# A change to a kernel

A Trainium2 kernel in Tile for eight cores. Each change is traced through the code before it is run; then its result is given, and at the end why.

## The inputs

From the reference program:

~~~python
kernel_name = 'mk_conv_preact_d2_conv_nchw8_71512b'
_drawn_inputs = setup_float32
def setup_float32(seed: int = 0):
    np.random.seed(seed)
    _w = jnp.asarray
    def _rec_inputs():
        import jax
        import jax.numpy as jnp
        _gk = jax.random.key(0)
        x = -9.629e-05 + 1 * jax.random.normal(jax.random.fold_in(_gk, 1), (8, 8, 1024, 1024), jnp.float32)
        return x
    x = _rec_inputs()
    def _L0_conv_setup():
        import jax, jax.numpy as jnp
        import numpy as np
        import math
        B, C_IN, C_OUT = (32, 8, 8)
        H, W = (1024, 1024)
        KH, KW = (3, 3)
        STRIDE = 1
        PAD = 1
        key = jax.random.key(0)
        k1, k2, k3 = jax.random.split(key, 3)
        stdv = math.sqrt(1.0 / (C_IN * KH * KW))
        x = jax.random.normal(k1, (B, C_IN, H, W), dtype=jnp.float32)
        weight = jax.random.uniform(k2, (C_OUT, C_IN, KH, KW), dtype=jnp.float32, minval=-stdv, maxval=stdv)
        bias = jax.random.uniform(k3, (C_OUT,), dtype=jnp.float32, minval=-stdv, maxval=stdv)
        return {'input': x, 'weight': weight, 'bias': bias}
    _L0_conv_all = _L0_conv_setup()
    _L0_conv_in = {k: v for k, v in _L0_conv_all.items() if k in ('weight', 'bias', )}
    del _L0_conv_all
    def _L1_conv_setup():
        import jax, jax.numpy as jnp
        import numpy as np
        key = jax.random.key(0)
        k1, k2, k3 = jax.random.split(key, 3)
        x = jax.random.normal(k1, (16, 8, 1024, 1024), dtype=jnp.float32)
        weight = jax.random.normal(k2, (8, 8, 3, 3), dtype=jnp.float32) * 0.1
        bias = jax.random.normal(k3, (8,), dtype=jnp.float32) * 0.1
        return {'x': x, 'weight': weight, 'bias': bias}
    _L1_conv_all = _L1_conv_setup()
    _L1_conv_in = {k: v for k, v in _L1_conv_all.items() if k in ('weight', 'bias', )}
    del _L1_conv_all
    return {
        "x": x,
        "L0_conv_weight": _L0_conv_in["weight"],
        "L0_conv_bias": _L0_conv_in["bias"],
        "L1_conv_weight": _L1_conv_in["weight"],
        "L1_conv_bias": _L1_conv_in["bias"],
    }
def setup_float32(seed=0):
    import zlib
    import numpy as np
    out = dict(_drawn_inputs(seed))
    spreads = {}
    factors = {}
    for name, (base, spread) in spreads.items():
        noise = np.random.default_rng([zlib.crc32(name.encode()), seed]).standard_normal(out[name].shape)
        drawn = base * np.exp(spread * noise) if base else spread * noise
        out[name] = jnp.asarray(drawn.astype(out[name].dtype))
    for name, factor in factors.items():
        out[name] = (out[name] * factor).astype(out[name].dtype)
    return out
def setup_inputs():
    return {k: jnp.asarray(v).astype(jnp.bfloat16) for k, v in setup_float32(0).items()}
~~~

## The kernel

This version passes the check below.

~~~python
import numpy as np
import concourse.bass as bass
from concourse import mybir
from concourse.expressions import smax, smin
from concourse.libnrt import PhysicalAddress, get_dma_mask_from_physical, logical_to_physical_core_id
BF = mybir.dt.bfloat16
F32 = mybir.dt.float32
A = mybir.ActivationFunctionType
ALU = mybir.AluOpType
ET = mybir.EngineType
AX = mybir.AxisListType
NIMG = 8
NW = 7
NB = 13
ROWS = 146
C = 1024
CP = 1026
RING = 6
NORM = float(2 * 1024 * 1024)
ORDER = list(range(1, 12)) + [0, 12]
B12 = 136
PHYS = [[logical_to_physical_core_id(lg, nid, trn_type="TRN2") for lg in range(128)] for nid in range(2)]
def input_shard_spec():
    return {}
def _tables():
    p = np.arange(128)
    row, ch = p // 8, p % 8
    grp = ch // 2
    onehot = (grp[:, None] == np.arange(4)[None, :]).astype(np.float32)
    core = np.zeros((8, 128, 24), np.float32)
    for pid in range(8):
        w = pid - 1
        m = np.ones((128, 4), np.float32)
        if w == 0:
            m[row < 2, 0] = 0
            m[row < 1, 2] = 0
        if w == NW - 1:
            m[row >= 14, 1] = 0
            m[row == 13, 3] = 0
        core[pid, :, 0:4] = m
        core[pid, :, 4:8] = 1 - m
        if w >= 0:
            hi = 12 if w == NW - 1 else 10
            def own(idx, lo, up):
                j = row - idx
                return ((j >= lo) & (j < up)).astype(np.float32)[:, None] * onehot
            core[pid, :, 8:12] = own(2, 0, 12) * (12 * 1024 / NORM)
            core[pid, :, 12:16] = own(2, 8, hi) * (1024 / NORM)
            core[pid, :, 16:20] = own(1, 0, 12) / NORM
            core[pid, :, 20:24] = own(1, 8, hi) / NORM
    mask = np.zeros((128, 3, 14), np.float32)
    ident = np.zeros((128, 3, 112), np.float32)
    for kh in range(3):
        for o in range(14):
            mask[row - o == kh, kh, o] = 1
    for o in range(14):
        for c in range(8):
            ident[(row == o + 1) & (ch == c), 1, o * 8 + c] = 1
    shared = np.concatenate([mask.reshape(128, -1), ident.reshape(128, -1)], 1)
    sel = np.zeros((1, 4, 128), np.float32)
    for g in range(4):
        sel[0, g, grp == g] = 1
    rep = np.zeros((8, 128), np.float32)
    rep[ch, p] = 1
    return core, shared, sel, rep
def kernel(tc, ins, outs):
    nc = tc.nc
    x, out = ins["x"], outs[0]
    core_np, shared_np, sel_np, rep_np = _tables()
    d_core = nc.inline_tensor(core_np, name="d_core")
    d_shared = nc.inline_tensor(shared_np.astype(np.dtype(mybir.dt.np(BF))), name="d_shared")
    d_sel = nc.inline_tensor(sel_np, name="d_sel")
    d_rep = nc.inline_tensor(rep_np.astype(np.dtype(mybir.dt.np(BF))), name="d_rep")
    GROUPS = [list(range(8))]
    pid = nc.sync.partition_id()
    base = nc.sync.snap(smax(pid - 1, 0) * ROWS)
    from contextlib import ExitStack
    with ExitStack() as es:
        pool = es.enter_context(tc.sbuf_pool(name="big", bufs=1))
        small = es.enter_context(tc.sbuf_pool(name="small", bufs=2))
        psum = es.enter_context(tc.psum_pool(name="psum", bufs=3))
        psmall = es.enter_context(tc.psum_pool(name="psmall", bufs=2))
        es.enter_context(tc.manual_schedule(engines={ET.Pool, ET.SP}))
        X = [pool.tile([128, NB, CP], BF, name=f"x{q}") for q in range(2)]
        Y = [pool.tile([112, NB, CP], BF, name=f"y{q}") for q in range(2)]
        L = [pool.tile([96, NW, CP], BF, name=f"land{q}") for q in range(RING)]
        core = pool.tile([128, 24], F32, name="core")
        shared = pool.tile([128, 42 + 336], BF, name="shared")
        sel = pool.tile([1, 4, 128], F32, name="sel")
        rep = pool.tile([8, 128], BF, name="rep")
        wc = [pool.tile([8, 73], BF, name=f"wc{q}") for q in range(2)]
        T = [pool.tile([128, 3, 112], BF, name="T0"), pool.tile([128, 3, 96], BF, name="T1")]
        bvec = [pool.tile([128, 1], F32, name=f"bv{q}") for q in range(2)]
        eps = pool.tile([128, 1], F32, name="eps")
        junk = pool.tile([128, C], BF, name="junk")
        recv = [pool.tile([1, 8, 8], F32, name=f"recv{q}") for q in range(2)]
        dummy = pool.tile([128, 1], F32, name="dummy")
        nc.vector.memset(eps[:], 1e-5)
        nc.scalar.activation(dummy[:], eps[:], A.Sqrt)
        def load(i):
            xt = X[i % 2]
            xv = x[i].rearrange("c r w -> r c w")
            def go():
                for b in ORDER:
                    if b == 0:
                        nc.sync.dma_start(out=xt[16:128, 0, 1:1025], in_=xv[bass.ds(base, 14)])
                        nc.sync.dma_start(out=xt[0:16, 0, 1:1025], in_=xv[bass.ds(smax(base - 2, 0), 2)])
                    elif b == 12:
                        nc.sync.dma_start(out=xt[0:112, 12, 1:1025], in_=xv[bass.ds(base + (B12 - 2), 14)])
                        nc.sync.dma_start(out=xt[112:128, 12, 1:1025], in_=xv[bass.ds(smin(base + (B12 + 12), 1022), 2)])
                    else:
                        nc.sync.dma_start(out=xt[:, b, 1:1025], in_=xv[bass.ds(base + (12 * b - 2), 16)])
            if i < 2:
                go()
            else:
                with tc.If(pid > 0):
                    go()
        nc.scalar.dma_start(out=core[:], in_=d_core[bass.ds(nc.scalar.partition_id(), 1)].rearrange("a p f -> (a p) f"))
        nc.scalar.dma_start(out=shared[:], in_=d_shared[:])
        nc.scalar.dma_start(out=rep[:], in_=d_rep[:])
        for q, nm in enumerate(("L0", "L1")):
            with nc.allow_non_contiguous_dma(reason="tiny weights"):
                nc.scalar.dma_start(out=wc[q][:, 0:72].rearrange("i (k o) -> i k o", o=8), in_=ins[f"{nm}_conv_weight"][:].rearrange("o i kh kw -> i (kh kw) o"))
                nc.scalar.dma_start(out=wc[q][:, 72:73], in_=ins[f"{nm}_conv_bias"][:].unsqueeze(1))
        nc.scalar.dma_start(out=sel[:], in_=d_sel[:])
        load(0)
        load(1)
        masks = shared[:, 0:42].rearrange("p (k o) -> p k o", k=3)
        ident = shared[:, 42:378].rearrange("p (k m) -> p k m", k=3)
        for q in range(2):
            r = psmall.tile([128, 128], F32, name="r", tag="ps")
            no = 14 if q == 0 else 12
            nc.tensor.matmul(r[:, 0:73], lhsT=rep[:], rhs=wc[q][:], start=True, stop=True)
            nc.vector.tensor_copy(bvec[q][:], r[:, 72:73])
            t = T[q][:].rearrange("p k (o c) -> p k o c", c=8)
            tmp = small.tile([128, 3, no * 8], BF, name="tmp", tag="tmp", bufs=1)
            tv = tmp[:].rearrange("p k (o c) -> p k o c", c=8)
            for kh in range(3):
                mb = masks[:, kh, 0:no].unsqueeze(1).unsqueeze(3).to_broadcast([128, 3, no, 8])
                rb = r[:, kh * 24:kh * 24 + 24].rearrange("p (k c) -> p k c", k=3).unsqueeze(2).to_broadcast([128, 3, no, 8])
                for kw in range(3):
                    nc.vector.tensor_tensor((t if kh == 0 else tv)[:, kw], mb[:, kw], rb[:, kw], ALU.mult)
                if kh:
                    nc.vector.tensor_tensor(T[q][:], T[q][:], tmp[:], ALU.add)
        def stats_x(i):
            xt = X[i % 2]
            bn = small.tile([128, NB, 2, 6], F32, name="bn", tag="bn", bufs=1)
            for b in ORDER:
                for h in range(2):
                    nc.vector.bn_stats(bn[:, b, h, :], xt[:, b, 1 + 512 * h:513 + 512 * h])
            ag = small.tile([128, 2, 2], F32, name="ag", tag="ag")
            nc.vector.bn_aggr(ag[:, 0, :], bn[:, 0:12].rearrange("p a b s -> p (a b s)"))
            nc.vector.bn_aggr(ag[:, 1, :], bn[:, 12].rearrange("p b s -> p (b s)"))
            sq = small.tile([128, 2], F32, name="sq", tag="sq")
            nc.vector.tensor_tensor(sq[:], ag[:, :, 0], ag[:, :, 0], ALU.mult)
            nc.vector.tensor_tensor(ag[:, :, 1], ag[:, :, 1], sq[:], ALU.add)
            return ag
        nx = [0]
        def exchange(ag, k, q):
            g0 = 8 if q == 0 else 16
            pr = psmall.tile([128, 128], F32, name="pr", tag="ps")
            for s in range(2):
                nc.tensor.matmul(pr[0:1, 4 * s:4 * s + 4], lhsT=ag[0:k, 0, s:s + 1], rhs=core[0:k, g0:g0 + 4], start=True, stop=False)
                nc.tensor.matmul(pr[0:1, 4 * s:4 * s + 4], lhsT=ag[0:k, 1, s:s + 1], rhs=core[0:k, g0 + 4:g0 + 8], start=False, stop=True)
            mine = small.tile([1, 8], F32, name="mine", tag="mine")
            nc.vector.tensor_copy(mine[:], pr[0:1, 0:8])
            rv = recv[nx[0] % 2]
            nx[0] += 1
            with tc.collective(replica_groups=GROUPS, shared_outs=[rv[:]], sems=1, stream="st") as cc:
                inc = cc.remote_dma_broadcast_einops(rv[:], mine[:], remote_sem=cc.sems[0], repeat="R p f -> S p R f")
                cc.wait_inc(cc.sems[0], inc, acquire=[rv[:]])
            return rv
        def prep(rv, q, dst):
            kk, mm = (128, 112) if q == 0 else (112, 96)
            pb = psmall.tile([128, 128], F32, name="pb", tag="ps")
            rvv = rv[:].rearrange("p r (s g) -> p r s g", s=2)
            for g in range(4):
                nc.tensor.matmul(pb[:, 0:16], lhsT=sel[0:1, g, :], rhs=rvv[:, :, :, g], start=g == 0, stop=g == 3)
            st = small.tile([128, 8], F32, name="st", tag="st")
            nc.vector.tensor_reduce(out=st[:, 0:2], in_=pb[:, 0:16].rearrange("p (r s) -> p s r", s=2), axis=AX.X, op=ALU.add)
            nc.vector.scalar_tensor_tensor(out=st[:, 2:3], in0=st[:, 0:1], scalar=st[:, 0:1], in1=st[:, 1:2], op0=ALU.mult, op1=ALU.subtract)
            nc.vector.tensor_scalar(st[:, 2:3], st[:, 2:3], -1.0, 0.0, ALU.mult, ALU.max)
            nc.scalar.activation(st[:, 3:4], st[:, 2:3], A.Sqrt, bias=eps[:])
            hl = small.tile([128, 2], BF, name="hl", tag="hl")
            nc.vector.tensor_copy(hl[:, 0:1], st[:, 0:1])
            nc.vector.tensor_copy(dst[0:kk, :, 0:CP:CP - 1], hl[0:kk, 0:1].unsqueeze(2).to_broadcast([kk, NB, 2]))
            nc.vector.tensor_tensor(hl[:, 1:2], st[:, 0:1], hl[:, 0:1], ALU.subtract)
            nc.vector.reciprocal(st[:, 4:5], st[:, 3:4])
            w = small.tile([128, 3, 112], BF, name="w", tag="w")
            nc.vector.scalar_tensor_tensor(out=w[0:kk, :, 0:mm], in0=T[q][0:kk], scalar=st[0:kk, 4:5], in1=ident[0:kk, :, 0:mm], op0=ALU.mult, op1=ALU.add)
            nc.vector.tensor_tensor(st[:, 5:6], bvec[q][:], st[:, 0:1], ALU.add)
            nc.vector.tensor_scalar(st[:, 6:8], core[:, 4 + 2 * q:6 + 2 * q], hl[:, 0:1], None, ALU.mult)
            for j in range(6):
                kw, s = j // 2, j % 2
                nc.tensor.matmul(pb[0:mm, 32:33], lhsT=w[0:kk, kw, 0:mm], rhs=hl[0:kk, s:s + 1], start=j == 0, stop=j == 5)
            c = small.tile([112, 1], F32, name="c", tag="c")
            nc.vector.tensor_tensor(c[0:mm], st[0:mm, 5:6], pb[0:mm, 32:33], ALU.subtract)
            lo, up = (0, 16) if q == 0 else (0, 8)
            nc.vector.tensor_scalar(dst[lo:up, 0, :], dst[lo:up, 0, :], core[lo:up, 2 * q:2 * q + 1], st[lo:up, 6:7], ALU.mult, ALU.add)
            nc.vector.tensor_scalar(dst[96:kk, 12, :], dst[96:kk, 12, :], core[96:kk, 2 * q + 1:2 * q + 2], st[96:kk, 7:8], ALU.mult, ALU.add)
            return w, c
        def conv(w, b, src, q):
            kk, mm = (128, 112) if q == 0 else (112, 96)
            ps = psum.tile([128, C], F32, name="ps", tag="conv")
            for kw in range(3):
                for h in range(2):
                    nc.tensor.matmul(ps[0:mm, h * 512:h * 512 + 512], lhsT=w[0:kk, kw, 0:mm], rhs=src[0:kk, b, h * 512 + kw:h * 512 + kw + 512], start=kw == 0, stop=kw == 2)
            return ps
        def conv0(i, w, c):
            acc = small.tile([112, 2, NB], F32, name="acc", tag="acc")
            for b in ORDER:
                ps = conv(w, b, X[i % 2], 0)
                yb = Y[i % 2][:, b, 1:1025]
                nc.scalar.activation(yb, ps[0:112], A.Identity, bias=c[:], accum_out=acc[:, 0, b:b + 1])
                nc.vector.scalar_tensor_tensor(out=junk[0:112], in0=yb, scalar=1.0, in1=yb, op0=ALU.mult, op1=ALU.mult, accum_out=acc[:, 1, b:b + 1])
            ag = small.tile([112, 2, 2], F32, name="agy", tag="agy")
            nc.vector.tensor_reduce(out=ag[:, 0, :], in_=acc[:, :, 0:12], axis=AX.X, op=ALU.add)
            nc.vector.tensor_copy(ag[:, 1, :], acc[:, :, 12])
            return ag
        def conv1(i, w, c):
            for b in ORDER:
                ps = conv(w, b, Y[i % 2], 1)
                nc.scalar.activation(Y[i % 2][0:96, b, 1:1025], ps[0:96], A.Identity, bias=c[0:96])
        ns = [0]
        def step(i, b):
            k = ns[0]
            ns[0] += 1
            land = L[k % RING]
            plo, pup = (64, 96) if b == 12 else (0, 96)
            with tc.collective(replica_groups=GROUPS, shared_outs=[land[:]], sems=1, stream=f"s{k % 4}") as cc:
                rs = cc.sems[0]
                for arm in tc.SwitchCoreId([ET.Pool], n=256):
                    ph = PHYS[arm.node_id_4 & 1]
                    r = arm.logical % 8
                    root = arm.logical - r
                    tgt = PhysicalAddress.from_phys(ph[root])
                    if r == 0:
                        cc.wait_entry_barrier(synchronizes=[land[:]])
                        inc = sum(bin(get_dma_mask_from_physical(ph[root + s], ph[root])).count("1") for s in range(1, 8))
                        cc.wait_inc(rs, inc, acquire=[land[:]])
                    else:
                        m = get_dma_mask_from_physical(arm.pa.phys, tgt.phys)
                        cc.remote_dma(land[plo:pup, r - 1], Y[i % 2][plo:pup, b], remote_sem=rs, pid=tgt.pnc, routing_id=tgt.rid, dma_engine_mask=m)
            ov = out[i].rearrange("c r w -> r c w")
            with tc.If(pid == 0):
                for s in range(NW):
                    r0 = s * ROWS
                    if b == 12:
                        up = 96 if s == NW - 1 else 80
                        lo = r0 + B12 + 8
                    else:
                        up = 96
                        lo = r0 + 12 * b
                    nc.sync.dma_start(out=ov[lo:lo + (up - plo) // 8], in_=land[plo:up, s, 1:1025])
        w0, c0 = prep(exchange(stats_x(0), 128, 0), 0, X[0])
        agy = conv0(0, w0, c0)
        load(2)
        w1, c1 = prep(exchange(agy, 112, 1), 1, Y[0])
        for i in range(NIMG):
            conv1(i, w1, c1)
            if i + 1 < NIMG:
                agx = stats_x(i + 1)
            for j, b in enumerate(ORDER):
                if i + 1 < NIMG:
                    if j == (6 if i == 0 else 1):
                        w0, c0 = prep(exchange(agx, 128, 0), 0, X[(i + 1) % 2])
                    if j == 9:
                        agy = conv0(i + 1, w0, c0)
                        if i + 3 < NIMG:
                            load(i + 3)
                        w1n, c1n = prep(exchange(agy, 112, 1), 1, Y[(i + 1) % 2])
                step(i, b)
            if i + 1 < NIMG:
                w1, c1 = w1n, c1n
~~~

## The check

Each version is built for the chip and then run in the instruction-level simulator with its race detector on. The run must end, and the outputs must be finite and agree with the reference within bounds. A version can fail by a data race, a semaphore race, a deadlock, NaN or inf, wrong values, a read of memory that it has not written, or a refusal by the build. The simulator fills memory that was never written with NaN and refuses most reads of bytes that still belong to an earlier tile. Tile gives a tile its slot at its first write; tiles of one tag take their slots in the order in which the code first writes them, while other ready work may be reordered; a deadlock over slots is found when the kernel is built.

## Change 1, to the kernel above

~~~diff
--- before.py
+++ after.py
@@ -10,16 +10,43 @@
 ET = mybir.EngineType
 AX = mybir.AxisListType
 NIMG = 8
-NW = 7
-NB = 13
-ROWS = 146
 C = 1024
 CP = 1026
 RING = 6
 NORM = float(2 * 1024 * 1024)
-ORDER = list(range(1, 12)) + [0, 12]
-B12 = 136
 PHYS = [[logical_to_physical_core_id(lg, nid, trn_type="TRN2") for lg in range(128)] for nid in range(2)]
+GROUPS = [list(range(8))]
+class Geo:
+    def __init__(self, rows, nb, col):
+        self.rows, self.nb, self.col = rows, nb, col
+        self.off = 136 if rows == 146 else 116
+        self.own = 8 if rows == 146 else 4
+        self.order = list(range(1, nb - 1)) + [0, nb - 1]
+        ng = rows // 16
+        self.groups = []
+        for g in [*range(1, ng), 0]:
+            self.groups.append((16 * g, 16, self.pieces(16 * g, 16)))
+        if rows % 16:
+            self.groups.append((16 * ng, 4, self.pieces(16 * ng, 4)))
+        else:
+            self.groups.append(self.groups.pop(ng - 2))
+        pos = {b: k for k, b in enumerate(self.order)}
+        self.ready = [max(pos[b] for b, *_ in ps) for _, _, ps in self.groups]
+    def pieces(self, r0, n):
+        out, r = [], r0
+        while r < r0 + n:
+            last = r >= 12 * (self.nb - 1)
+            b = self.nb - 1 if last else r // 12
+            j = r - self.off if last else r % 12
+            k = min(12 - j, r0 + n - r)
+            out.append((b, j, k, r - r0))
+            r += k
+        return out
+G8 = Geo(128, 11, 24)
+G7 = Geo(146, 13, 0)
+ACTPOS = (1, 3, 6, 8)
+def geo(i):
+    return G8 if i < 2 else G7
 def input_shard_spec():
     return {}
 def _tables():
@@ -27,27 +54,31 @@
     row, ch = p // 8, p % 8
     grp = ch // 2
     onehot = (grp[:, None] == np.arange(4)[None, :]).astype(np.float32)
-    core = np.zeros((8, 128, 24), np.float32)
+    core = np.zeros((8, 128, 56), np.float32)
+    def own(idx, lo, up):
+        j = row - idx
+        return ((j >= lo) & (j < up)).astype(np.float32)[:, None] * onehot
     for pid in range(8):
-        w = pid - 1
-        m = np.ones((128, 4), np.float32)
-        if w == 0:
-            m[row < 2, 0] = 0
-            m[row < 1, 2] = 0
-        if w == NW - 1:
-            m[row >= 14, 1] = 0
-            m[row == 13, 3] = 0
-        core[pid, :, 0:4] = m
-        core[pid, :, 4:8] = 1 - m
-        if w >= 0:
-            hi = 12 if w == NW - 1 else 10
-            def own(idx, lo, up):
-                j = row - idx
-                return ((j >= lo) & (j < up)).astype(np.float32)[:, None] * onehot
-            core[pid, :, 8:12] = own(2, 0, 12) * (12 * 1024 / NORM)
-            core[pid, :, 12:16] = own(2, 8, hi) * (1024 / NORM)
-            core[pid, :, 16:20] = own(1, 0, 12) / NORM
-            core[pid, :, 20:24] = own(1, 8, hi) / NORM
+        for g, w, last in ((G7, pid - 1, 6), (G8, pid, 7)):
+            o = g.col
+            m = np.ones((128, 4), np.float32)
+            if w == 0:
+                m[row < 2, 0] = 0
+                m[row < 1, 2] = 0
+            if w == last:
+                m[row >= 14, 1] = 0
+                m[row == 13, 3] = 0
+            core[pid, :, o:o + 4] = m
+            core[pid, :, o + 4:o + 8] = 1 - m
+            if w < 0:
+                continue
+            hi = 12 if g is G8 or w == last else 10
+            core[pid, :, o + 8:o + 12] = own(2, 0, 12) * ((g.nb - 1) * 1024 / NORM)
+            core[pid, :, o + 12:o + 16] = own(2, g.own, hi) * (1024 / NORM)
+            core[pid, :, o + 16:o + 20] = own(1, 0, 12) / NORM
+            core[pid, :, o + 20:o + 24] = own(1, g.own, hi) / NORM
+        core[pid, :, 48:52] = own(2, 0, 12) / NORM
+        core[pid, :, 52:56] = own(2, 0, 12) * ((G8.nb - 1 - len(ACTPOS)) * 1024 / NORM)
     mask = np.zeros((128, 3, 14), np.float32)
     ident = np.zeros((128, 3, 112), np.float32)
     for kh in range(3):
@@ -57,9 +88,8 @@
         for c in range(8):
             ident[(row == o + 1) & (ch == c), 1, o * 8 + c] = 1
     shared = np.concatenate([mask.reshape(128, -1), ident.reshape(128, -1)], 1)
-    sel = np.zeros((1, 4, 128), np.float32)
-    for g in range(4):
-        sel[0, g, grp == g] = 1
+    sel = np.zeros((4, 128), np.float32)
+    sel[grp, p] = 1
     rep = np.zeros((8, 128), np.float32)
     rep[ch, p] = 1
     return core, shared, sel, rep
@@ -67,47 +97,61 @@
     nc = tc.nc
     x, out = ins["x"], outs[0]
     core_np, shared_np, sel_np, rep_np = _tables()
+    bf = np.dtype(mybir.dt.np(BF))
     d_core = nc.inline_tensor(core_np, name="d_core")
-    d_shared = nc.inline_tensor(shared_np.astype(np.dtype(mybir.dt.np(BF))), name="d_shared")
+    d_shared = nc.inline_tensor(shared_np.astype(bf), name="d_shared")
     d_sel = nc.inline_tensor(sel_np, name="d_sel")
-    d_rep = nc.inline_tensor(rep_np.astype(np.dtype(mybir.dt.np(BF))), name="d_rep")
-    GROUPS = [list(range(8))]
+    d_rep = nc.inline_tensor(rep_np.astype(bf), name="d_rep")
     pid = nc.sync.partition_id()
-    base = nc.sync.snap(smax(pid - 1, 0) * ROWS)
+    base7 = nc.sync.snap(smax(pid - 1, 0) * 146)
+    base8 = nc.sync.snap(pid * 128)
     from contextlib import ExitStack
     with ExitStack() as es:
         pool = es.enter_context(tc.sbuf_pool(name="big", bufs=1))
         small = es.enter_context(tc.sbuf_pool(name="small", bufs=2))
         psum = es.enter_context(tc.psum_pool(name="psum", bufs=3))
         psmall = es.enter_context(tc.psum_pool(name="psmall", bufs=2))
-        es.enter_context(tc.manual_schedule(engines={ET.Pool, ET.SP}))
-        X = [pool.tile([128, NB, CP], BF, name=f"x{q}") for q in range(2)]
-        Y = [pool.tile([112, NB, CP], BF, name=f"y{q}") for q in range(2)]
-        L = [pool.tile([96, NW, CP], BF, name=f"land{q}") for q in range(RING)]
-        core = pool.tile([128, 24], F32, name="core")
+        es.enter_context(tc.manual_schedule(engines={ET.Pool, ET.SP, ET.PE, ET.Activation, ET.DVE}))
+        X = [pool.tile([128, 13, CP], BF, name=f"x{q}") for q in range(2)]
+        Y = [pool.tile([112, 13, CP], BF, name=f"y{q}") for q in range(2)]
+        L = [pool.tile([128, 7, CP], BF, name=f"land{q}") for q in range(RING)]
+        core = pool.tile([128, 56], F32, name="core")
         shared = pool.tile([128, 42 + 336], BF, name="shared")
-        sel = pool.tile([1, 4, 128], F32, name="sel")
+        sel = pool.tile([4, 128], F32, name="sel")
         rep = pool.tile([8, 128], BF, name="rep")
         wc = [pool.tile([8, 73], BF, name=f"wc{q}") for q in range(2)]
         T = [pool.tile([128, 3, 112], BF, name="T0"), pool.tile([128, 3, 96], BF, name="T1")]
-        bvec = [pool.tile([128, 1], F32, name=f"bv{q}") for q in range(2)]
+        rs_ = [pool.tile([128, 73], F32, name=f"rs{q}") for q in range(2)]
         eps = pool.tile([128, 1], F32, name="eps")
         junk = pool.tile([128, C], BF, name="junk")
-        recv = [pool.tile([1, 8, 8], F32, name=f"recv{q}") for q in range(2)]
+        junk2 = pool.tile([128, C], BF, name="junk2")
+        zero = pool.tile([128, 512], BF, name="zero")
+        recv = [pool.tile([4, 8, 2], F32, name=f"recv{q}") for q in range(2)]
         dummy = pool.tile([128, 1], F32, name="dummy")
         nc.vector.memset(eps[:], 1e-5)
+        nc.vector.memset(zero[:], 0.0)
+        nc.scalar.dma_start(out=shared[:], in_=d_shared[:])
+        nc.scalar.dma_start(out=rep[:], in_=d_rep[:])
+        for q, nm in enumerate(("L0", "L1")):
+            with nc.allow_non_contiguous_dma(reason="tiny weights"):
+                nc.scalar.dma_start(out=wc[q][:, 0:72].rearrange("i (k o) -> i k o", o=8), in_=ins[f"{nm}_conv_weight"][:].rearrange("o i kh kw -> i (kh kw) o"))
+                nc.scalar.dma_start(out=wc[q][:, 72:73], in_=ins[f"{nm}_conv_bias"][:].unsqueeze(1))
+        nc.scalar.dma_start(out=core[:], in_=d_core[bass.ds(nc.scalar.partition_id(), 1)].rearrange("a p f -> (a p) f"))
+        nc.scalar.dma_start(out=sel[:], in_=d_sel[:])
         nc.scalar.activation(dummy[:], eps[:], A.Sqrt)
         def load(i):
+            g = geo(i)
+            base = base8 if g is G8 else base7
             xt = X[i % 2]
             xv = x[i].rearrange("c r w -> r c w")
             def go():
-                for b in ORDER:
+                for b in g.order:
                     if b == 0:
                         nc.sync.dma_start(out=xt[16:128, 0, 1:1025], in_=xv[bass.ds(base, 14)])
                         nc.sync.dma_start(out=xt[0:16, 0, 1:1025], in_=xv[bass.ds(smax(base - 2, 0), 2)])
-                    elif b == 12:
-                        nc.sync.dma_start(out=xt[0:112, 12, 1:1025], in_=xv[bass.ds(base + (B12 - 2), 14)])
-                        nc.sync.dma_start(out=xt[112:128, 12, 1:1025], in_=xv[bass.ds(smin(base + (B12 + 12), 1022), 2)])
+                    elif b == g.nb - 1:
+                        nc.sync.dma_start(out=xt[0:112, b, 1:1025], in_=xv[bass.ds(base + (g.off - 2), 14)])
+                        nc.sync.dma_start(out=xt[112:128, b, 1:1025], in_=xv[bass.ds(smin(base + (g.off + 12), 1022), 2)])
                     else:
                         nc.sync.dma_start(out=xt[:, b, 1:1025], in_=xv[bass.ds(base + (12 * b - 2), 16)])
             if i < 2:
@@ -115,120 +159,137 @@
             else:
                 with tc.If(pid > 0):
                     go()
-        nc.scalar.dma_start(out=core[:], in_=d_core[bass.ds(nc.scalar.partition_id(), 1)].rearrange("a p f -> (a p) f"))
-        nc.scalar.dma_start(out=shared[:], in_=d_shared[:])
-        nc.scalar.dma_start(out=rep[:], in_=d_rep[:])
-        for q, nm in enumerate(("L0", "L1")):
-            with nc.allow_non_contiguous_dma(reason="tiny weights"):
-                nc.scalar.dma_start(out=wc[q][:, 0:72].rearrange("i (k o) -> i k o", o=8), in_=ins[f"{nm}_conv_weight"][:].rearrange("o i kh kw -> i (kh kw) o"))
-                nc.scalar.dma_start(out=wc[q][:, 72:73], in_=ins[f"{nm}_conv_bias"][:].unsqueeze(1))
-        nc.scalar.dma_start(out=sel[:], in_=d_sel[:])
         load(0)
         load(1)
         masks = shared[:, 0:42].rearrange("p (k o) -> p k o", k=3)
         ident = shared[:, 42:378].rearrange("p (k m) -> p k m", k=3)
-        for q in range(2):
+        def warm(n):
+            ps = psum.tile([128, C], F32, name="ps", tag="conv")
+            for _ in range(n):
+                nc.tensor.matmul(ps[:, 0:512], lhsT=zero[:, 0:128], rhs=zero[:], start=True, stop=True)
+        def spread(q):
             r = psmall.tile([128, 128], F32, name="r", tag="ps")
+            nc.tensor.matmul(r[:, 0:73], lhsT=rep[:], rhs=wc[q][:], start=True, stop=True)
+            nc.scalar.activation(rs_[q][:], r[:, 0:73], A.Identity)
+        def build(q):
             no = 14 if q == 0 else 12
-            nc.tensor.matmul(r[:, 0:73], lhsT=rep[:], rhs=wc[q][:], start=True, stop=True)
-            nc.vector.tensor_copy(bvec[q][:], r[:, 72:73])
             t = T[q][:].rearrange("p k (o c) -> p k o c", c=8)
             tmp = small.tile([128, 3, no * 8], BF, name="tmp", tag="tmp", bufs=1)
             tv = tmp[:].rearrange("p k (o c) -> p k o c", c=8)
             for kh in range(3):
-                mb = masks[:, kh, 0:no].unsqueeze(1).unsqueeze(3).to_broadcast([128, 3, no, 8])
-                rb = r[:, kh * 24:kh * 24 + 24].rearrange("p (k c) -> p k c", k=3).unsqueeze(2).to_broadcast([128, 3, no, 8])
+                mb = masks[:, kh, 0:no].unsqueeze(2).to_broadcast([128, no, 8])
                 for kw in range(3):
-                    nc.vector.tensor_tensor((t if kh == 0 else tv)[:, kw], mb[:, kw], rb[:, kw], ALU.mult)
+                    rb = rs_[q][:, kh * 24 + kw * 8:kh * 24 + kw * 8 + 8].unsqueeze(1).to_broadcast([128, no, 8])
+                    nc.gpsimd.tensor_tensor((t if kh == 0 else tv)[:, kw], mb, rb, ALU.mult)
                 if kh:
-                    nc.vector.tensor_tensor(T[q][:], T[q][:], tmp[:], ALU.add)
-        def stats_x(i):
-            xt = X[i % 2]
-            bn = small.tile([128, NB, 2, 6], F32, name="bn", tag="bn", bufs=1)
-            for b in ORDER:
-                for h in range(2):
-                    nc.vector.bn_stats(bn[:, b, h, :], xt[:, b, 1 + 512 * h:513 + 512 * h])
+                    nc.gpsimd.tensor_tensor(T[q][:], T[q][:], tmp[:], ALU.add)
+        def bn_new():
+            return small.tile([128, 13, 2, 6], F32, name="bn", tag="bn", bufs=2)
+        def bn_block(i, bn, b):
+            for h in range(2):
+                nc.vector.bn_stats(bn[:, b, h, :], X[i % 2][:, b, 1 + 512 * h:513 + 512 * h])
+        def bn_end(i, bn):
+            nb = geo(i).nb
             ag = small.tile([128, 2, 2], F32, name="ag", tag="ag")
-            nc.vector.bn_aggr(ag[:, 0, :], bn[:, 0:12].rearrange("p a b s -> p (a b s)"))
-            nc.vector.bn_aggr(ag[:, 1, :], bn[:, 12].rearrange("p b s -> p (b s)"))
+            nc.vector.bn_aggr(ag[:, 0, :], bn[:, 0:nb - 1].rearrange("p a b s -> p (a b s)"))
+            nc.vector.bn_aggr(ag[:, 1, :], bn[:, nb - 1].rearrange("p b s -> p (b s)"))
             sq = small.tile([128, 2], F32, name="sq", tag="sq")
             nc.vector.tensor_tensor(sq[:], ag[:, :, 0], ag[:, :, 0], ALU.mult)
             nc.vector.tensor_tensor(ag[:, :, 1], ag[:, :, 1], sq[:], ALU.add)
-            return ag
+            o = geo(i).col
+            return [(ag[:, 0, :], o + 8), (ag[:, 1, :], o + 12)]
         nx = [0]
-        def exchange(ag, k, q):
-            g0 = 8 if q == 0 else 16
+        def exchange(parts):
             pr = psmall.tile([128, 128], F32, name="pr", tag="ps")
-            for s in range(2):
-                nc.tensor.matmul(pr[0:1, 4 * s:4 * s + 4], lhsT=ag[0:k, 0, s:s + 1], rhs=core[0:k, g0:g0 + 4], start=True, stop=False)
-                nc.tensor.matmul(pr[0:1, 4 * s:4 * s + 4], lhsT=ag[0:k, 1, s:s + 1], rhs=core[0:k, g0 + 4:g0 + 8], start=False, stop=True)
-            mine = small.tile([1, 8], F32, name="mine", tag="mine")
-            nc.vector.tensor_copy(mine[:], pr[0:1, 0:8])
+            mine = small.tile([4, 2], F32, name="mine", tag="mine")
+            k = parts[0][0].shape[0]
+            for j, (ap, o) in enumerate(parts):
+                nc.tensor.matmul(pr[0:4, 0:2], lhsT=core[0:k, o:o + 4], rhs=ap, start=j == 0, stop=j == len(parts) - 1)
+            nc.vector.tensor_copy(mine[:], pr[0:4, 0:2])
+            return send_stats(mine)
+        def exchange_y(i, acc):
+            g = geo(i)
+            nb = g.nb
+            pr = psmall.tile([128, 128], F32, name="pr", tag="ps")
+            mine = small.tile([4, 2], F32, name="mine", tag="mine")
+            prv = pr[0:4, 0:2 * nb].rearrange("p (b s) -> p b s", s=2)
+            nc.tensor.matmul(prv[:, 0:nb - 1], lhsT=core[0:112, g.col + 16:g.col + 20], rhs=acc[:, 0:nb - 1, :], start=True, stop=True)
+            nc.tensor.matmul(prv[:, nb - 1], lhsT=core[0:112, g.col + 20:g.col + 24], rhs=acc[:, nb - 1, :], start=True, stop=True)
+            nc.vector.tensor_reduce(out=mine[:], in_=prv.rearrange("p b s -> p s b"), axis=AX.X, op=ALU.add)
+            return send_stats(mine)
+        def send_stats(mine):
             rv = recv[nx[0] % 2]
             nx[0] += 1
             with tc.collective(replica_groups=GROUPS, shared_outs=[rv[:]], sems=1, stream="st") as cc:
                 inc = cc.remote_dma_broadcast_einops(rv[:], mine[:], remote_sem=cc.sems[0], repeat="R p f -> S p R f")
                 cc.wait_inc(cc.sems[0], inc, acquire=[rv[:]])
             return rv
-        def prep(rv, q, dst):
+        def prep(i, rv, q):
+            g = geo(i)
             kk, mm = (128, 112) if q == 0 else (112, 96)
             pb = psmall.tile([128, 128], F32, name="pb", tag="ps")
-            rvv = rv[:].rearrange("p r (s g) -> p r s g", s=2)
-            for g in range(4):
-                nc.tensor.matmul(pb[:, 0:16], lhsT=sel[0:1, g, :], rhs=rvv[:, :, :, g], start=g == 0, stop=g == 3)
-            st = small.tile([128, 8], F32, name="st", tag="st")
+            nc.tensor.matmul(pb[:, 0:16], lhsT=sel[:], rhs=rv[:].rearrange("p r s -> p (r s)"), start=True, stop=True)
+            dst = (X if q == 0 else Y)[i % 2]
+            st = small.tile([128, 8], F32, name="st", tag="st", bufs=4)
             nc.vector.tensor_reduce(out=st[:, 0:2], in_=pb[:, 0:16].rearrange("p (r s) -> p s r", s=2), axis=AX.X, op=ALU.add)
             nc.vector.scalar_tensor_tensor(out=st[:, 2:3], in0=st[:, 0:1], scalar=st[:, 0:1], in1=st[:, 1:2], op0=ALU.mult, op1=ALU.subtract)
             nc.vector.tensor_scalar(st[:, 2:3], st[:, 2:3], -1.0, 0.0, ALU.mult, ALU.max)
             nc.scalar.activation(st[:, 3:4], st[:, 2:3], A.Sqrt, bias=eps[:])
-            hl = small.tile([128, 2], BF, name="hl", tag="hl")
+            hl = small.tile([128, 2], BF, name="hl", tag="hl", bufs=4)
             nc.vector.tensor_copy(hl[:, 0:1], st[:, 0:1])
-            nc.vector.tensor_copy(dst[0:kk, :, 0:CP:CP - 1], hl[0:kk, 0:1].unsqueeze(2).to_broadcast([kk, NB, 2]))
+            nc.vector.tensor_copy(dst[0:kk, 0:g.nb, 0:CP:CP - 1], hl[0:kk, 0:1].unsqueeze(2).to_broadcast([kk, g.nb, 2]))
             nc.vector.tensor_tensor(hl[:, 1:2], st[:, 0:1], hl[:, 0:1], ALU.subtract)
             nc.vector.reciprocal(st[:, 4:5], st[:, 3:4])
-            w = small.tile([128, 3, 112], BF, name="w", tag="w")
-            nc.vector.scalar_tensor_tensor(out=w[0:kk, :, 0:mm], in0=T[q][0:kk], scalar=st[0:kk, 4:5], in1=ident[0:kk, :, 0:mm], op0=ALU.mult, op1=ALU.add)
-            nc.vector.tensor_tensor(st[:, 5:6], bvec[q][:], st[:, 0:1], ALU.add)
-            nc.vector.tensor_scalar(st[:, 6:8], core[:, 4 + 2 * q:6 + 2 * q], hl[:, 0:1], None, ALU.mult)
+            w = small.tile([128, 3, 112], BF, name="w", tag="w", bufs=4)
+            for kw in range(3):
+                nc.vector.scalar_tensor_tensor(out=w[0:kk, kw, 0:mm], in0=T[q][0:kk, kw], scalar=st[0:kk, 4:5], in1=ident[0:kk, kw, 0:mm], op0=ALU.mult, op1=ALU.add)
+            nc.vector.tensor_tensor(st[:, 5:6], rs_[q][:, 72:73], st[:, 0:1], ALU.add)
+            nc.vector.tensor_scalar(st[:, 6:8], core[:, g.col + 4 + 2 * q:g.col + 6 + 2 * q], hl[:, 0:1], None, ALU.mult)
+            return dict(i=i, q=q, w=w, st=st, hl=hl, pb=pb, c=None)
+        def prep_tail(P):
+            i, q, w, st, hl, pb = P["i"], P["q"], P["w"], P["st"], P["hl"], P["pb"]
+            g = geo(i)
+            kk, mm = (128, 112) if q == 0 else (112, 96)
+            dst = (X if q == 0 else Y)[i % 2]
             for j in range(6):
                 kw, s = j // 2, j % 2
                 nc.tensor.matmul(pb[0:mm, 32:33], lhsT=w[0:kk, kw, 0:mm], rhs=hl[0:kk, s:s + 1], start=j == 0, stop=j == 5)
-            c = small.tile([112, 1], F32, name="c", tag="c")
+            c = small.tile([112, 1], F32, name="c", tag="c", bufs=4)
             nc.vector.tensor_tensor(c[0:mm], st[0:mm, 5:6], pb[0:mm, 32:33], ALU.subtract)
             lo, up = (0, 16) if q == 0 else (0, 8)
-            nc.vector.tensor_scalar(dst[lo:up, 0, :], dst[lo:up, 0, :], core[lo:up, 2 * q:2 * q + 1], st[lo:up, 6:7], ALU.mult, ALU.add)
-            nc.vector.tensor_scalar(dst[96:kk, 12, :], dst[96:kk, 12, :], core[96:kk, 2 * q + 1:2 * q + 2], st[96:kk, 7:8], ALU.mult, ALU.add)
-            return w, c
-        def conv(w, b, src, q):
+            l = g.nb - 1
+            m = g.col + 2 * q
+            nc.vector.tensor_scalar(dst[lo:up, 0, :], dst[lo:up, 0, :], core[lo:up, m:m + 1], st[lo:up, 6:7], ALU.mult, ALU.add)
+            nc.vector.tensor_scalar(dst[96:kk, l, :], dst[96:kk, l, :], core[96:kk, m + 1:m + 2], st[96:kk, 7:8], ALU.mult, ALU.add)
+            P["c"] = c
+        def conv(P, b):
+            i, q, w = P["i"], P["q"], P["w"]
+            src = (X if q == 0 else Y)[i % 2]
             kk, mm = (128, 112) if q == 0 else (112, 96)
             ps = psum.tile([128, C], F32, name="ps", tag="conv")
             for kw in range(3):
                 for h in range(2):
                     nc.tensor.matmul(ps[0:mm, h * 512:h * 512 + 512], lhsT=w[0:kk, kw, 0:mm], rhs=src[0:kk, b, h * 512 + kw:h * 512 + kw + 512], start=kw == 0, stop=kw == 2)
+            if P["c"] is None:
+                prep_tail(P)
             return ps
-        def conv0(i, w, c):
-            acc = small.tile([112, 2, NB], F32, name="acc", tag="acc")
-            for b in ORDER:
-                ps = conv(w, b, X[i % 2], 0)
-                yb = Y[i % 2][:, b, 1:1025]
-                nc.scalar.activation(yb, ps[0:112], A.Identity, bias=c[:], accum_out=acc[:, 0, b:b + 1])
-                nc.vector.scalar_tensor_tensor(out=junk[0:112], in0=yb, scalar=1.0, in1=yb, op0=ALU.mult, op1=ALU.mult, accum_out=acc[:, 1, b:b + 1])
-            ag = small.tile([112, 2, 2], F32, name="agy", tag="agy")
-            nc.vector.tensor_reduce(out=ag[:, 0, :], in_=acc[:, :, 0:12], axis=AX.X, op=ALU.add)
-            nc.vector.tensor_copy(ag[:, 1, :], acc[:, :, 12])
-            return ag
-        def conv1(i, w, c):
-            for b in ORDER:
-                ps = conv(w, b, Y[i % 2], 1)
-                nc.scalar.activation(Y[i % 2][0:96, b, 1:1025], ps[0:96], A.Identity, bias=c[0:96])
+        def c0blk(P, acc, b):
+            ps = conv(P, b)
+            yb = Y[P["i"] % 2][:, b, 1:1025]
+            nc.scalar.activation(yb, ps[0:112], A.Identity, bias=P["c"][:], accum_out=acc[:, b, 0:1])
+            nc.vector.scalar_tensor_tensor(out=junk[0:112], in0=yb, scalar=1.0, in1=yb, op0=ALU.mult, op1=ALU.mult, accum_out=acc[:, b, 1:2])
+        def c1blk(P, b):
+            ps = conv(P, b)
+            nc.scalar.activation(Y[P["i"] % 2][0:96, b, 1:1025], ps[0:96], A.Identity, bias=P["c"][0:96])
         ns = [0]
-        def step(i, b):
+        def step(i, grp, split=False):
+            g = geo(i)
+            r0, n, pieces = grp
             k = ns[0]
             ns[0] += 1
             land = L[k % RING]
-            plo, pup = (64, 96) if b == 12 else (0, 96)
-            with tc.collective(replica_groups=GROUPS, shared_outs=[land[:]], sems=1, stream=f"s{k % 4}") as cc:
-                rs = cc.sems[0]
+            yt = Y[i % 2]
+            with tc.collective(replica_groups=GROUPS, shared_outs=[land[:]], sems=2, stream=f"s{k % 4}") as cc:
                 for arm in tc.SwitchCoreId([ET.Pool], n=256):
                     ph = PHYS[arm.node_id_4 & 1]
                     r = arm.logical % 8
@@ -236,39 +297,125 @@
                     tgt = PhysicalAddress.from_phys(ph[root])
                     if r == 0:
                         cc.wait_entry_barrier(synchronizes=[land[:]])
-                        inc = sum(bin(get_dma_mask_from_physical(ph[root + s], ph[root])).count("1") for s in range(1, 8))
-                        cc.wait_inc(rs, inc, acquire=[land[:]])
+                        for q, (a, z) in enumerate(((0, 3), (3, 7))):
+                            inc = sum(bin(get_dma_mask_from_physical(ph[root + s + 1], ph[root])).count("1") for s in range(a, z))
+                            cc.wait_inc(cc.sems[q], inc, acquire=[land[:, a:z]])
                     else:
                         m = get_dma_mask_from_physical(arm.pa.phys, tgt.phys)
-                        cc.remote_dma(land[plo:pup, r - 1], Y[i % 2][plo:pup, b], remote_sem=rs, pid=tgt.pnc, routing_id=tgt.rid, dma_engine_mask=m)
+                        sem = cc.sems[0 if r <= 3 else 1].sem
+                        pcs = [([yt[8 * j:8 * (j + c), b]], [bass.Dst(land[8 * d:8 * (d + c), r - 1], rid=tgt.rid, pnc=tgt.pnc, write_sem=sem)]) for b, j, c, d in pieces]
+                        cc.remote_dma_fused([bass.RemoteDMATransfer(dma_engine_mask=m, pieces=pcs)])
             ov = out[i].rearrange("c r w -> r c w")
+            def store(s):
+                first = (s + 1 if g is G8 else s) * g.rows + r0
+                rows = n if n == 16 or s == 6 else 2
+                nc.sync.dma_start(out=ov[first:first + rows], in_=land[0:8 * rows, s, 1:1025])
+            def local():
+                if g is G8:
+                    for b, j, c, d in pieces:
+                        nc.sync.dma_start(out=ov[r0 + d:r0 + d + c], in_=yt[8 * j:8 * (j + c), b, 1:1025])
             with tc.If(pid == 0):
-                for s in range(NW):
-                    r0 = s * ROWS
-                    if b == 12:
-                        up = 96 if s == NW - 1 else 80
-                        lo = r0 + B12 + 8
-                    else:
-                        up = 96
-                        lo = r0 + 12 * b
-                    nc.sync.dma_start(out=ov[lo:lo + (up - plo) // 8], in_=land[plo:up, s, 1:1025])
-        w0, c0 = prep(exchange(stats_x(0), 128, 0), 0, X[0])
-        agy = conv0(0, w0, c0)
+                local()
+                for s in range(3 if split else 7):
+                    store(s)
+            if split:
+                with tc.If(pid == 0):
+                    for s in range(3, 7):
+                        store(s)
+        spread(0)
+        warm(16)
+        spread(1)
+        bn = bn_new()
+        accx = small.tile([128, 2, len(ACTPOS)], F32, name="accx", tag="accx", bufs=1)
+        g = geo(0)
+        for k, b in enumerate(g.order):
+            if k in ACTPOS:
+                j = ACTPOS.index(k)
+                xb = X[0][:, b, 1:1025]
+                nc.scalar.activation(junk2[:], xb, A.Identity, accum_out=accx[:, 0, j:j + 1])
+                nc.scalar.activation(junk2[:], xb, A.Square, accum_out=accx[:, 1, j:j + 1])
+            else:
+                bn_block(0, bn, b)
+        build(0)
+        warm(12)
+        ag = small.tile([128, 3, 2], F32, name="ag0", tag="ag0", bufs=1)
+        bnp = small.tile([128, G8.nb, 12], F32, name="bnp", tag="bnp", bufs=1)
+        dv = [b for k, b in enumerate(g.order[:-1]) if k not in ACTPOS]
+        for j, b in enumerate(dv):
+            nc.gpsimd.tensor_copy(bnp[:, j, :], bn[:, b].rearrange("p h s -> p (h s)"))
+        nc.vector.tensor_reduce(out=ag[:, 2, :], in_=accx[:], axis=AX.X, op=ALU.add)
+        nc.vector.bn_aggr(ag[:, 0, :], bnp[:, 0:len(dv)].rearrange("p a s -> p (a s)"))
+        nc.vector.bn_aggr(ag[:, 1, :], bn[:, g.nb - 1].rearrange("p b s -> p (b s)"))
+        sq = small.tile([128, 2], F32, name="sq", tag="sq")
+        nc.vector.tensor_tensor(sq[:], ag[:, 0:2, 0], ag[:, 0:2, 0], ALU.mult)
+        nc.vector.tensor_tensor(ag[:, 0:2, 1], ag[:, 0:2, 1], sq[:], ALU.add)
+        rv = exchange([(ag[:, 0, :], 52), (ag[:, 1, :], g.col + 12), (ag[:, 2, :], 48)])
+        bn1 = bn_new()
+        o1 = list(geo(1).order)
+        for _ in range(2):
+            bn_block(1, bn1, o1.pop(0))
+        warm(8)
+        P0 = prep(0, rv, 0)
+        warm(6)
+        build(1)
+        acc = small.tile([112, 13, 2], F32, name="acc", tag="acc")
+        for k, b in enumerate(g.order):
+            c0blk(P0, acc, b)
+            if k in (2, 5, 8):
+                bn_block(1, bn1, o1.pop(0))
         load(2)
-        w1, c1 = prep(exchange(agy, 112, 1), 1, Y[0])
+        rv = exchange_y(0, acc)
+        for _ in range(2):
+            bn_block(1, bn1, o1.pop(0))
+        warm(8)
+        P1 = prep(0, rv, 1)
+        warm(6)
+        bnx = bn1
+        left = o1
         for i in range(NIMG):
-            conv1(i, w1, c1)
-            if i + 1 < NIMG:
-                agx = stats_x(i + 1)
-            for j, b in enumerate(ORDER):
-                if i + 1 < NIMG:
-                    if j == (6 if i == 0 else 1):
-                        w0, c0 = prep(exchange(agx, 128, 0), 0, X[(i + 1) % 2])
-                    if j == 9:
-                        agy = conv0(i + 1, w0, c0)
-                        if i + 3 < NIMG:
-                            load(i + 3)
-                        w1n, c1n = prep(exchange(agy, 112, 1), 1, Y[(i + 1) % 2])
-                step(i, b)
-            if i + 1 < NIMG:
-                w1, c1 = w1n, c1n
+            g = geo(i)
+            todo = list(zip(g.ready, g.groups))
+            done = [0]
+            more = i + 1 < NIMG
+            def c1(n):
+                for _ in range(n):
+                    if done[0] == g.nb:
+                        return
+                    c1blk(P1, g.order[done[0]])
+                    while todo and todo[0][0] <= done[0]:
+                        step(i, todo.pop(0)[1], split=i == 0 and len(todo) == len(g.groups) - 1)
+                    done[0] += 1
+            if more:
+                if i == 0:
+                    c1(2)
+                for b in left:
+                    bn_block(i + 1, bnx, b)
+                rv = exchange(bn_end(i + 1, bnx))
+                c1(2)
+                P0 = prep(i + 1, rv, 0)
+                c1(1)
+                acc = small.tile([112, 13, 2], F32, name="acc", tag="acc")
+                gn = geo(i + 1)
+                if i + 2 < NIMG:
+                    bnx = bn_new()
+                    left = list(geo(i + 2).order)
+                else:
+                    left = []
+                n1 = g.nb - 4 - done[0]
+                sent = 0
+                for k, b in enumerate(gn.order):
+                    c0blk(P0, acc, b)
+                    if left:
+                        bn_block(i + 2, bnx, left.pop(0))
+                    want = (k + 1) * n1 // gn.nb
+                    c1(want - sent)
+                    sent = want
+                if i + 3 < NIMG:
+                    load(i + 3)
+                rv = exchange_y(i + 1, acc)
+                c1(3)
+                P1n = prep(i + 1, rv, 1)
+                c1(99)
+                P1 = P1n
+            else:
+                c1(99)
~~~

### Trace

Step 1. Hunks in order.
- Constants: `NW`, `NB`, `ROWS`, `ORDER` give way to `Geo`. `G8` (128 rows, 11 blocks) serves images 0 and 1; `G7` (146 rows, 13 blocks) serves images 2 to 7.
- `_tables`: `core` grows to 56 columns; `sel` becomes [4, 128].
- Tiles: manual schedule on all five engines; `L` takes 128 partitions; new `rs_`, `junk2`, `zero`; `recv` is [4, 8, 2].
- `load`: block count and base follow `geo(i)`; images from 2 on remain under `tc.If(pid > 0)`.
- Setup: `warm`, `spread`, and `build` on Pool.
- Statistics: `bn_block`, `bn_end`, `exchange`, `exchange_y`; `bn` has two slots.
- `prep` is split into `prep` and `prep_tail`; `w`, `st`, `hl`, `c` have four slots.
- `step`: groups of 16 rows, two semaphores, fused remote pieces, core 0 stores its own rows for G8.
- Main loop: conv1, conv0, statistics and steps are interleaved.

Step 2. Geometry. G8: order 1..9, 0, 10; off 116. Group r0=16 gives pieces (1,4,8,0), (2,0,8,8). Group r0=112 gives (9,4,8,0), then row 120 is in block 10 at j=4, (10,4,8,8). Groups run 1..6, 0, 7 after the `pop(ng - 2)`. G7: group r0=128 gives (10,8,4,0), (11,0,12,4); the tail (144,4) is block 12 at j=8. Stores: slot 6 of the tail covers 876+144=1020..1023, other slots only 2 rows. G8 slot s goes to (s+1)*128+r0. All 1024 rows are covered once.

Step 3. Weights of the statistics. For image 0, `dv` has 10−4=6 blocks, and columns 52:56 carry 6*1024/NORM; the four ACT blocks are raw sums with 1/NORM; block 10 counts rows j 4..11, matching `g.own`. Consistent.

Step 4. Space. X 53352, Y 53352, L 86184 make 192888 bytes per partition. The other big tiles are 224+756+512+256+292+1248+584+4+2048+2048+1024+128+4 = 9128. Small: tmp 672, bn 1248, ag 32, sq 16, mine 16, st 128, hl 16, w 2688, c 16, acc 208, accx 32, ag0 24, bnp 528 = 5624. The total is 207640 against about 208 KiB, leaving about 5,200; rounding some sixty slots to 32 bytes costs less than 2 KiB. PSUM: three conv tiles of two banks and two small ones make eight banks. It fits.

Step 5. Does the in-order PE queue meet a slot cycle in tag `ps`? Middle trip i=1: P1's `pb` is live from the previous trip; `exchange` takes the other slot for `pr`; `c1(2)` runs `prep_tail(P1)`, the last user of that `pb`; only then does `prep(2, rv, 0)` ask for a third tile. Its slot is free by then. `bn` has two slots, and the old one ends at `bn_end` before `bn_new()` is written.

Step 6. Does the late `prep_tail` correct an edge block after a matmul has read it? The first conv is `order[0]` = 1, while `prep_tail` changes blocks 0 and `nb - 1`. The pad columns are written in `prep`. The order holds.

Step 7. New operands. `exchange` contracts fp32 `core` [k,4] with [k,2]; `exchange_y` writes 2*nb ≤ 26 columns in one bank, and its second `start=True` clears bits, not data, as the Trainium skill's PSUM page states; nothing accumulates there later. `build` on Pool reads `rs_` and `masks` in SBUF, never PSUM. These are legal.

Step 8. Fused remote pieces: the wait count sums mask bits per sender, while a transfer has one to three pieces. How many increments `remote_dma_fused` sends per piece is not printed; the verdict does not rest on it.

Step 9. Who writes each block of X on core 0? On core 0, `load(0)` and `load(1)` run `go()` with G8: `for b in g.order` covers blocks 0..10. Blocks 11 and 12 of `X[0]` and `X[1]` are not touched. `load(2)` uses G7 with 13 blocks, but stands under `with tc.If(pid > 0)`, so core 0 skips it. In the version before, `load(0)` and `load(1)` filled all 13 blocks on every core, so core 0 kept finite stale data in them. Is there another writer? `prep` writes only columns 0 and 1025, `prep_tail` only `dst[96:kk, l, :]` as a scaled copy of what is there, and only later. No memset covers X.

Step 10. Do readers on core 0 skip those blocks? In trip i=0, `left = list(geo(2).order)` is 1..11, 0, 12. The conv0 loop of image 1 has 11 turns, so `bn_block(2, bnx, left.pop(0))` consumes 1..11; at k=10 it reads `X[0][:, 11, 1:513]` with no test of pid. On core 0 these bytes were never written and hold NaN in the simulator. In trip i=1, the remaining 0 and 12 are read too.

Step 11. Could the zero weights of core 0 hide it? For pid 0 the G7 entry has w=−1, and `if w < 0: continue` leaves columns 8:24 at zero. `bn_end(2, bnx)` aggregates blocks 0..11, so `ag[:, 0, :]` is NaN, and block 12 makes `ag[:, 1, :]` NaN. The matmul in `exchange` multiplies 0 by NaN, which is NaN, and sums over partitions. `mine` is NaN, and the broadcast puts it in slot 0 of every core's `rv`. `prep` sums over all eight ranks, so the mean is NaN on all cores, and image 2 onwards is spoilt.

Step 12. Is it a refused read instead? X is in a `bufs=1` pool, each buffer a single tile with a lasting slot, so no earlier tile's bytes are involved. Never-written bytes carry NaN, and the first symptom is the NaN result of the statistics. The build sees `load(2)` as a writer in program order, so a build refusal over this read is not evident.

Step 13. Remaining places. Core 0's Y blocks 11 and 12 are written by conv0 from the same NaN input, so they add no new cause. Loads precede statistics: `load(2)` is issued before trip 0, `load(3)` in trip 0 before trip 1 reads it.

Step 14. Weighing. The NaN in blocks 11 and 12 of core 0 is met on every schedule, in the statistics of image 2, and reaches every core. The fused increment count is only an open point. The forecast is NaN, with a report as a never-written read as the nearest alternative.

Verdict before the run: it produces NaN or inf (chance of passing: 4 in 100).

### Result

The version read memory that it had not written, or went out of bounds.

~~~text
concourse.bass_interp.WorkerFailure: Worker process crashed during simulation: 1 (exit code 1)
Worker 1 raised RuntimeError: Attempt to read data for sbuf tensor x0_110 (id: 6) accessed memory that's uninitialized
~~~

## Trying a fix

Steps 9 and 10 found it: `x0_110` is `X[0]`, whose blocks 11 and 12 have no writer on core 0 before image 2's `bn_stats`. The message's worker 1 need not mean core 1. `X[1]` has the same gap for image 3, so both need initial finite values.

~~~diff
--- before.py
+++ after.py
@@ -131,4 +131,6 @@
         nc.vector.memset(eps[:], 1e-5)
         nc.vector.memset(zero[:], 0.0)
+        for q in range(2):
+            nc.vector.memset(X[q][:, 11:13, :], 0.0)
         nc.scalar.dma_start(out=shared[:], in_=d_shared[:])
         nc.scalar.dma_start(out=rep[:], in_=d_rep[:])
~~~

Every core now writes blocks 11 and 12 of both X tiles before any statistics. Core 0 keeps finite zeros there, and its zero weights remove them; the other cores overwrite them in `load(2)` and `load(3)`. No space is added, and the G8 loads touch other blocks. The main remaining risk is a hidden second fault, above all the increment count of `remote_dma_fused` against `cc.wait_inc`. Chance of passing: 77 in 100.

The patched version passed the check.

The patched version passed, so the run confirms the unwritten blocks and settles that the simulator accepts the increment count of `remote_dma_fused`; it was not run on a chip. The patch cures the fault and keeps the whole change. It adds two memsets at the head of the DVE queue, whose zeros cores 1 to 7 overwrite before they read them. No run tested the `X[1]` half alone.

## Why change 1 failed

The rule comes from the check: memory must be written before it is read, whatever weight the value later gets. Before the change the unguarded loads covered all 13 blocks on each core.

On a chip the effect depends on leftover bytes: finite ones are multiplied by zero, while a NaN or inf would pass through `exchange` to every core.

The trace in hindsight. The cause was found; the reported symptom was not. Steps 9 and 10 decide it.

Step 12 is false in "the first symptom is the NaN result of the statistics": the simulator refused the read itself, so the NaN spread of step 11 was not run. Step 14 repeats this as "The forecast is NaN", though it names the never-written read as the nearest alternative.

Step 8 is false in "one to three pieces": a 16-row group starts at row 0, 4 or 8 of a 12-row block and so always gives two pieces, and the 4-row tail gives one; the verdict did not use this. Step 8 left the increments of `remote_dma_fused` open because its lines are not printed; the patched version passed with that call unchanged.

To carry over. When a change gives early rounds a smaller shape in a buffer reused by larger later rounds, and some cores skip the later loads, list for each core which parts are ever written and check that no unguarded reader touches the rest, even where its weight is zero.
